# A change to a kernel

A Trainium2 kernel in raw Bass. Each change is traced through the code before it is run; then its result is given, and at the end why.

## The inputs

From the reference program:

~~~python
kernel_name = 'mk_conv_seq_d2_conv_nchw256_7ca1c2'
~~~

The reference program's inputs, by name, type and shape:

~~~text
x: float32 [4, 256, 64, 64]
L0_conv_w1: float32 [16, 256]
L0_conv_b1: float32 [16]
L1_conv_weights: float32 [256, 256, 3, 3]
L1_conv_gamma: float32 [256]
L1_conv_beta: float32 [256]
~~~

## The kernel

This version passes the check below. Parts that the changes do not touch are left out, as marked.

~~~python
from contextlib import ExitStack
import numpy as np
import concourse.bass as bass
from concourse import mybir
F32 = mybir.dt.float32
F32R = mybir.dt.float32r
BF16 = mybir.dt.bfloat16
I16 = mybir.dt.int16
ALU = mybir.AluOpType
ACT = mybir.ActivationFunctionType
AX = mybir.AxisListType
ds = bass.ds
NB, C, H, W = 4, 256, 64, 64
N = H * W
CT = C // 128
KF = 16
KE = 3 * KF
KS = KE + 2
S0 = 64
MT = N // 128
QC = 512
QT = QC // 128
CH = N // QC
NT = NB * CH
GM = 2
G = MT // GM
NG = NT * G
GW = GM * QC
SU = 2 * G
LAG = 24
RP = 3
SL = N // 512
FW = 512
FU = N // (2 * FW)
XP = 6
XB = 3
XG = MT // 4
DEN = 10.0
EPS = 1e-5
TAPS = 9
PW = W + 2
UR = 16
UN = H // UR
UP = UR // 2
VK = 4
VLEN = VK * CT * UP * PW
PADLEN = CT * (UR + 2) * PW
YX = VLEN - 3 * UR * W
def v_view(t):
    return t[:, 0:VLEN].rearrange("p (k c r w) -> p k c r w", k=VK, c=CT, w=PW)
def pad_view(t):
    return t[:, 0:PADLEN // 2].bitcast(BF16).rearrange("p (c r w) -> p c r w", c=CT, w=PW)
def load_x2(sp, x2d, b, to, sems):
    view = x2d.rearrange("(b t p n) -> b t p n", t=CT, p=128, n=N)
    per = UR * W
    for k in range(UN):
        for c in range(CT):
            sp.dma_start(to[:, c, k * per:(k + 1) * per], view[b, c, :, k * per:(k + 1) * per]
                         ).then_inc(sems[k], 16)
def sign_unit(nc, act, b, u, r, r_in, due, pads, signed, tiles=range(CT)):
    lo, hi = max(u * UR - 1, 0), min((u + 1) * UR + 1, H)
    for k in range(lo // UR, (hi - 1) // UR + 1):
        act.wait_ge(r_in[k], due)
    row = lo - (u * UR - 1)
    for c in tiles:
        nc.scalar.activation(pads[u % 2][:, c, row:row + hi - lo, 1:1 + W],
                             r[:, c, lo * W:hi * W].rearrange("p (h w) -> p h w", w=W),
                             ACT.Sign).then_inc(signed, 1)
def transform_unit(nc, pad, v, v_done):
    d = [pad[:, :, k:k + 2 * UP - 1:2, :] for k in range(4)]
    nc.gpsimd.tensor_tensor(v[:, 0], d[0], d[2], ALU.subtract)
    nc.gpsimd.tensor_tensor(v[:, 1], d[1], d[2], ALU.add)
    nc.gpsimd.tensor_tensor(v[:, 2], d[2], d[1], ALU.subtract)
    nc.gpsimd.tensor_tensor(v[:, 3], d[1], d[3], ALU.subtract).then_inc(v_done, 1)
def attention(nc, x, xt, w1r, cols, wn, wt, rd, x2d, T0, shared):
    xn, An, Bn, fw, tab, wk, al, sems = shared
    w_in, w_signed, wk_done, al_done, r0_in, pad_zero, signed, v_done, x2_stored = sems
    pads = [pad_view(fw), pad_view(tab)]
    V = [v_view(An), v_view(Bn)]
    sw = [xn[:, c, TAPS * C:TAPS * C * 3 // 2].bitcast(BF16).rearrange("p (t o) -> p t o", o=C) for c in range(CT)]
    with ExitStack() as ctx:
        def sb(name, shape, dt):
            return ctx.enter_context(nc.sbuf_tensor(name, shape, dt))
        def ps(name, shape, dt=F32):
            return ctx.enter_context(nc.psum_tensor(name, shape, dt))
        def sem(name):
            return ctx.enter_context(nc.semaphore(name))
        T = [T0, sb("T1", [128, N], F32R)]
        U = [sb(f"U{k}", [128, QC], F32R) for k in range(2)]
        xh = sb("xh", [128, MT, C], F32R)
        xl = sb("xl", [128, MT, C], F32R)
        P = sb("P", [128, 2, GW], F32)
# ... lines 93 to 96 left out
        R = sb("R", [128, QC], F32)
# ... lines 98 to 106 left out
        negm = sb("negm", [128, QT], F32)
        den = sb("den", [128, QT], F32)
        col = sb("col", [128, 2], F32)
        Fp = [xn[:, 1, k * FW:(k + 1) * FW] for k in range(2)]
        f1 = [xn[:, 1, (2 + k) * FW:(3 + k) * FW] for k in range(2)]
        hl = [xn[:, 1, (4 + k) * FW:(5 + k) * FW] for k in range(2)]
        w1s = xn[:, 1, 6 * FW:6 * FW + CT * 64].rearrange("p (c k) -> p c k", c=CT)
        xp = [t[:, k * 2048:(k + 1) * 2048].bitcast(F32).rearrange("p (c n) -> p c n", c=CT)
              for t in (An, Bn) for k in range(2)]
        xp += [t[:, 0:1024].rearrange("p (c n) -> p c n", c=CT) for t in (fw, tab)]
        landed = [wk[:, :, :, :, :].rearrange("p c k x o -> p (c k x o)")[
            :, m * 8 * C:(m + 1) * 8 * C].bitcast(F32).rearrange("p (k c) -> p k c", k=4) for m in range(XB)]
        acc_t = [ps(f"acct_{c}", [128, QC]) for c in range(CT)]
# ... lines 120 to 122 left out
        scw = ps("scw", [128, GW])
        sc = [scw[:, k * 512:(k + 1) * 512] for k in range(2)]
        wide = [scw, ee, accb]
        w1_in = sem("w1_in")
        col_in = sem("col_in")
        fill_done = sem("fill_done")
        xp_in = [sem(f"xp_in{k}") for k in range(XP)]
        f_filled = sem("f_filled")
        fp_done = sem("fp_done")
        f1_done = sem("f1_done")
        hl_done = sem("hl_done")
        ts_in = [sem(f"ts_in{k}") for k in range(2)]
        te_in = [sem(f"te_in{k}") for k in range(2)]
# ... lines 136 to 168 left out
        PA = G * (NT - 1)
        UH = LAG - 2
        def unit_count(v):
            return v + 1 - UH if v >= 2 * UH else v // 2 + 1
        def unit_at(v):
            t, w = divmod(v, SU)
            pair, half = divmod(w, 2)
            j, i = divmod(pair, QT)
            return t, 2 * j + half, i
        HEAD_F = {0: (0, 1, 2), 4: (3,)}
        HEAD_HL = {0: (0, 1), 2: (2,), 4: (3,)}
        steps = [divmod(n, G) for n in range(-LAG, NG)]
        xb = x.rearrange("(b t p n) -> b p t n", t=CT, p=128, n=N)
        def projected(t, g):
            b, q = divmod(t, CH)
            if t >= 0 and b < NB - 1 and 1 <= q <= FU and g == 5:
                return (b + 1) * FU + q - 1
            return None
        def part_groups(t):
            if t == NT - 1:
                return (1, 2, 3, 4, 5, 6)
            if t % CH == 0:
                return (2, 5, 8, 11, 12, 13)
            if t % CH == CH - 1:
                return (1, 2, 3, 6, 9, 12)
            return (1, 3, 5, 7, 12, 13)
        def split_at(t, g):
            b, q = divmod(t, CH)
            if t < 0 or q not in (0, CH - 1):
                return None
            n = g + (G if q == 0 else 0) - 3
            nxt = b if q == 0 else b + 1
            if n % 3 == 2 or not 0 <= n // 3 < XG or not 0 < nxt < NB:
                return None
            return 2 * (nxt * XG + n // 3) + n % 3
        block = ctx.enter_context(nc.Block())
        @block.sync
        def _(sp):
            def load_piece(s):
                if s >= XP:
                    sp.wait_ge(f_filled, 2 * ((s - XP) // 2 + 1))
                b, sl = divmod(s, SL)
                sp.dma_start(xp[s % XP], xb[b, :, :, sl * 512:(sl + 1) * 512]).then_inc(xp_in[s % XP], 16)
            def load_xt(m):
                if m >= XB:
                    sp.wait_ge(xl_done, 2 * (m - XB + 1))
                at = m * (4 * 128 * C)
                sp.dma_start(landed[m % XB].rearrange("p k c -> p (k c)"),
                             xt[at:at + 4 * 128 * C].rearrange("(p n) -> p n", p=128)).then_inc(xt_in[m % XB], 16)
            def load_res(t):
                b, q = divmod(t, CH)
                if t >= 2:
                    sp.wait_ge(x2_stored, 16 * (t - 1))
                sp.dma_start(xres[:, t % 2], xb[b, :, :, q * QC:(q + 1) * QC]).then_inc(xres_in[t % 2], 16)
            def f_rows(s):
                b, k = divmod(s, FU)
                if b >= 2:
                    sp.wait_ge(e_done, (b - 1) * CH * G)
                sp.wait_ge(hl_done, s + 1)
                for base, landed_in in ((S0, ts_in), (0, te_in)):
                    for j in range(2):
                        at = (2 * k + j) * 512
                        sp.dma_start(T[b % 2][base:base + KS, at:at + 512].bitcast(F32),
                                     hl[s % 2][j * S0:j * S0 + KS, :]).then_inc(landed_in[s % 2], 16)
            def scan_rows(t):
                b, q = divmod(t, CH)
                s = b * FU + q // 2
                if t < 2:
                    sp.wait_ge(hl_done, 1)
                else:
                    sp.wait_ge(ts_in[s % 2], 32 * (s // 2 + 1))
                if t >= 2:
                    sp.wait_ge(s_done, unit_count(SU * (t - 1) - 1))
                    sp.wait_ge(ue_in[t % 2], 16 * (t // 2))
                if t < 2:
                    src, row, s = hl[0], t * S0, slice(0, QC)
                else:
                    src, row, s = T[b % 2].bitcast(F32), S0, slice(q * QC, (q + 1) * QC)
                for to, at in ((0, 0), (1, 2), (2, 1)):
                    sp.dma_start(U[t % 2][S0 + to * KF:S0 + (to + 1) * KF, :].bitcast(F32),
                                 src[row + at * KF:row + (at + 1) * KF, s]).then_inc(us_in[t % 2], 16)
            def energy_rows(t):
                sp.wait_ge(us_in[t % 2], 48 * (t // 2 + 1))
                if t >= 2:
                    sp.wait_ge(e_done, G * (t - 1))
                sp.dma_start(U[t % 2][0:KE, :].bitcast(F32), U[t % 2][S0:S0 + KE, :].bitcast(F32)).then_inc(ue_in[t % 2], 16)
            def shift_rows(t):
                sp.wait_ge(row_done, t + 1)
                for j in range(4):
                    sp.dma_start(U[t % 2][KE:KS, :].bitcast(F32).rearrange("k (i c) -> k i c", i=QT)[
                        :, :, j * 32:(j + 1) * 32], rows_t[j * 32:j * 32 + 2 * QT, :]).then_inc(row_in, 16)
                if t >= 1:
                    sp.wait_ge(r_in, 16 * t)
                for j in range(4):
                    sp.dma_start(rd.rearrange("(i c) -> i c", i=QT)[:, j * 32:(j + 1) * 32],
                                 rows_t[j * 32 + 2 * QT:j * 32 + 3 * QT, :]).then_inc(rd_out, 16)
            def load_r(t):
                sp.wait_ge(rd_out, 64 * (t + 1))
                if t >= 1:
                    sp.wait_ge(top_done, CT * t)
                    sp.wait_ge(scaled, CT * t)
                sp.dma_start(R[:], rd.rearrange("(o n) -> o n", o=1).to_broadcast([128, QC])).then_inc(r_in, 16)
            def store_x2(t):
                b, q = divmod(t, CH)
                sp.wait_ge(x2_done, CT * (t + 1))
                sp.dma_start(x2d.rearrange("(b t p n) -> b p t n", t=CT, p=128, n=N)[b, :, :, q * QC:(q + 1) * QC],
                             xres[:, t % 2]).then_inc(x2_stored, 16)
            sp.dma_start(w1s, w1r.rearrange("(t p) k -> p t k", p=128)).then_inc(w1_in, 16)
            load_piece(0)
            load_piece(1)
            sp.dma_start(col[:], cols).then_inc(col_in, 16)
            for s in range(2, XP):
                load_piece(s)
            for s in range(XP, SL):
                load_piece(s)
            scan_rows(0)
            f_rows(0)
            scan_rows(1)
            for s in range(1, FU):
                f_rows(s)
                load_xt(s - 1)
            load_res(0)
            for t in range(-1, NT):
                b, q = divmod(t, CH)
                for g in range(G):
                    if g == 1 and 0 <= t + 1 < NT:
                        energy_rows(t + 1)
# ... lines 296 to 301 left out
                    if g == 2 and t >= 1:
                        load_res(t)
                    if g == 6 and t >= 0 and q < 4 and b < NB - 1:
                        for s in range(2):
                            load_piece((b + 1) * SL + q * 2 + s)
                    if g == 8 and t >= 0 and projected(t, 5) is not None:
                        f_rows(projected(t, 5))
                    if g == 9 and t + 3 < NT:
                        scan_rows(t + 3)
                    if g == 11 and 0 <= t + 1 < NT:
                        shift_rows(t + 1)
                    if t >= 0 and q == CH - 1 and b < NB - 1:
                        if g == 0:
# ... lines 315 to 320 left out
                    if t == NT - 3 and g == 13:
                        for c in range(CT):
                            sp.dma_start(xn[:, c, 0:TAPS * C], wt[c]).then_inc(w_in, 16)
                    if t == NT - 2 and g == 12:
                        sp.wait_ge(w_signed, CT)
                        for c in range(CT):
                            sp.dma_start(xn[:, c, 0:TAPS * C], wn[c]).then_inc(w_in, 16)
                    if t == NT - 1 and g == 2:
                        sp.wait_ge(al_done, CT)
# ... lines 330 to 332 left out
            store_x2(NT - 2)
            store_x2(NT - 1)
        @block.tensor
        def _(pe):
            held = [None]
            def project(s, bank):
                for k in range(2 * s, 2 * s + 2):
                    pe.wait_ge(xp_in[k % XP], 16 * (k // XP + 1))
                for c in range(CT):
                    for j in range(2):
                        mm = pe.matmul(bank[j * S0:(j + 1) * S0, 0:512], w1s[:, c, :], xp[(2 * s + j) % XP][:, c, :],
                                       start=c == 0, stop=c == CT - 1)
                        if c == CT - 1:
                            mm.then_inc(f_filled, 1)
            def energy(e, k):
                t, g = divmod(e, G)
                b = t // CH
                m = g * GM + k
                return pe.matmul(ee[:, k * QC:(k + 1) * QC], T[b % 2][0:KS, m * 128:(m + 1) * 128],
                                 U[t % 2][0:KS, :], start=True, stop=True)
            def scan(v):
                t, j, i = unit_at(v)
                if v // 2 >= UH + 1:
                    pe.wait_ge(bsum_done, unit_count(v - 2))
                elif v % 2 == 0:
                    pe.wait_ge(bsum_done, (UH - 1) // 3 * 3 + 1)
                pe.matmul(sc[v % 2], U[t % 2][S0:S0 + KE, i * 128:(i + 1) * 128],
                          T[t // CH % 2][S0:S0 + KE, j * 512:(j + 1) * 512], start=True, stop=True).then_inc(s_done, 1)
            def scan_wide(u):
                t, j, i = unit_at(2 * u)
                if u >= 3:
                    pe.wait_ge(bsum_done, u - 2)
                for k in range(2):
                    mm = pe.matmul(wide[u % 3][:, k * 512:(k + 1) * 512],
                                   U[t % 2][S0:S0 + KE, i * 128:(i + 1) * 128],
                                   T[t // CH % 2][S0:S0 + KE, (j + k) * 512:(j + k + 1) * 512], start=True, stop=True)
                mm.then_inc(s_done, 1)
            def attend(t, g, c, i, half):
                k, w, p = ((0, xh, Ph), (0, xl, Ph), (1, xh, Ph), (1, xl, Ph), (0, xh, Pl), (1, xh, Pl))[i]
                s = (t * G + g) % RP
                rows = slice(half * 64, (half + 1) * 64)
                to = (acc_t, acc_b)[half][c]
                return pe.matmul(to[:, :], w[rows, g * GM + k, c * 128:(c + 1) * 128], p[rows, s, k * QC:(k + 1) * QC],
                                 start=g == 0 and i == 0, stop=g == G - 1 and i == 5)
            pe.wait_ge(w1_in, 16)
            for t, g in steps:
# ... lines 379 to 381 left out
                for s in HEAD_F.get(u, ()):
                    if s >= 2:
                        pe.wait_ge(fp_done, s - 1)
                    project(s, acc_t[s % 2])
                if 0 <= e < NG:
                    if e > 0:
                        pe.wait_ge(p_done, e)
                    else:
                        pe.wait_ge(bsum_done, (UH - 2) // 3 * 3 + 2)
                    if e % (G * CH) == 0:
                        for k in range(2):
                            pe.wait_ge(te_in[k], 32 * (e // (G * CH) + 1) * FU // 2)
                    if held[0]:
                        pe.wait_ge(*held[0])
                        held[0] = None
                    if e % G == 0:
                        pe.wait_ge(ue_in[e // G % 2], 16 * (e // G // 2 + 1))
                        pe.wait_ge(row_in, 64 * (e // G + 1))
                if u < NG:
                    if u % G == 0:
                        pe.wait_ge(us_in[u // G % 2], 48 * (u // G // 2 + 1))
                    if u < G and u % 4 == 0:
                        pe.wait_ge(ts_in[u // 4 % 2], 32 * (u // 8 + 1))
                    elif u % (G * CH) == 0:
                        for k in range(2):
                            pe.wait_ge(ts_in[k], 32 * (u // (G * CH) + 1) * FU // 2)
                if 0 <= e < NG:
                    energy(e, 0)
                if u < UH:
                    scan_wide(u)
                elif u < NG:
                    scan(2 * u)
# ... lines 414 to 421 left out
                for c in range(CT):
                    if n >= 0:
# ... lines 424 to 426 left out
                        if n == 0 and c == 0:
                            pe.wait_ge(fp_done, FU)
                            pe.wait_ge(bsum_done, (UH - 3) // 3 * 3 + 3)
                        for i in range(6):
# ... lines 431 to 447 left out
        def _(act):
            def exps(e):
                act.wait_ge(e_done, e + 1)
                if e >= 2:
                    act.wait_ge(pl_done, e - 1)
                mm = nc.scalar.activation(P[:, e % 2, :], ee[:], ACT.Exp)
                if e < PA:
                    mm.then_inc(p_done, 1)
                else:
                    act.wait_ge(av_done, 2 * (e - RP + 1))
                    nc.scalar.activation(Ph[:, e % RP, :], ee[:], ACT.Exp).then_inc(p_done, 1)
            def block_sum(v, to):
                t, j, i = unit_at(v)
                w = j * QT + i
                act.wait_ge(nmax_done, unit_count(v))
                nc.scalar.activation(to, to, ACT.Exp, bias=nb[:, t % 2, w:w + 1],
                                     accum_out=bsum[:, t % 2, w:w + 1]).then_inc(bsum_done, 1)
            def copy_bottom(t, c):
                if c == 0:
                    act.wait_ge(acc_done, 2 * (t + 1))
                else:
                    act.wait_ge(av_done, 2 * G * (t + 1))
                if t > 0:
                    act.wait_ge(x2_done, CT * (t - 1) + c + 1)
                nc.scalar.copy(tb[:, c, :], acc_b[c][:]).then_inc(bot_done, 1)
            def copy_f(s, bank):
                act.wait_ge(f_filled, 2 * (s + 1))
                if s >= 2:
                    act.wait_ge(hl_done, s - 1)
                nc.scalar.activation(Fp[s % 2][0:S0 + KS, :], bank[0:S0 + KS, 0:512], ACT.Identity,
                                     bias=col[0:S0 + KS, 0:1]).then_inc(fp_done, 1)
            act.wait_ge(fill_done, 1)
            nc.scalar.activation(dd[:, 0:1], sr[:, 31:32], ACT.Exp)
            act.wait_ge(col_in, 16)
            for t, g in steps:
                n = t * G + g
                e, u = n + 2, n + LAG
# ... lines 485 to 504 left out
                if h is not None:
                    m, p = divmod(h, 2)
                    b, k = divmod(h, 2 * XG)
                    act.wait_ge(xt_in[m % XB], 16 * (m // XB + 1))
                    act.wait_ge(av_done, 2 * ((b * CH - 1) * G + k + 1))
                    nc.scalar.copy(xh[:, 2 * k:2 * k + 2, :], landed[m % XB][:, 2 * p:2 * p + 2, :]).then_inc(xh_done, 1)
                if t == NT - 2 and g in (8, 10):
# ... lines 512 to 517 left out
                    act.wait_ge(pad_zero, 2)
                    sign_unit(nc, act, 0, k, xn, r0_in, 32, pads, signed, (c,))
        @block.vector
        def _(dve):
            def split_f(s):
                dve.wait_ge(fp_done, s + 1)
                rows = slice(0, S0 + KS)
                nc.vector.tensor_copy(f1[s % 2][rows, :].bitcast(F32R), Fp[s % 2][rows, :]).then_inc(f1_done, 1)
                dve.wait_ge(f1_done, s + 1)
                if s >= 2:
                    dve.wait_ge(ts_in[s % 2], 32 * (s // 2))
                    dve.wait_ge(te_in[s % 2], 32 * (s // 2))
                if s == 2:
                    dve.wait_ge(us_in[0], 48)
                    dve.wait_ge(us_in[1], 48)
                nc.vector.scalar_tensor_tensor(hl[s % 2][rows, :].bitcast(F32R), f1[s % 2][rows, :], col[rows, 1:2],
                                               Fp[s % 2][rows, :], ALU.mult, ALU.add).then_inc(hl_done, 1)
            def block_max(v, of):
                t, j, i = unit_at(v)
                w = j * QT + i
                dve.wait_ge(s_done, unit_count(v))
                nc.vector.tensor_reduce(nb[:, t % 2, w:w + 1], of, AX.X, ALU.max,
                                        negate=True).then_inc(nmax_done, 1)
            def lower(e):
                if e < PA:
                    dve.wait_ge(ph_done, e + 1)
                else:
                    dve.wait_ge(p_done, e + 1)
                if e >= RP:
                    dve.wait_ge(av_done, 2 * (e - RP + 1))
                nc.vector.tensor_tensor(Pl[:, e % RP, :], P[:, e % 2, :], Ph[:, e % RP, :].bitcast(F32),
                                        ALU.subtract).then_inc(pl_done, 1)
            def scale_top(t, c):
                dve.wait_ge(r_in, 16 * (t + 1))
                if c == 0:
                    dve.wait_ge(acc_done, 2 * (t + 1))
                else:
                    dve.wait_ge(av_done, 2 * G * (t + 1))
                if t > 0:
                    dve.wait_ge(joined, CT * (t - 1) + c + 1)
                nc.vector.tensor_tensor(tc[:, c, :], acc_t[c][:], R[:], ALU.mult).then_inc(top_done, 1)
            def finish(c):
                t = NT - 1
# ... lines 561 to 571 left out
            def row_max(t):
                dve.wait_ge(nmax_done, unit_count(SU * (t + 1) - 1))
                if t > 0:
                    dve.wait_ge(stat_done, t)
                nc.vector.tensor_reduce(negm[:], nb[:, t % 2, :].rearrange("p (j i) -> p i j", i=QT), AX.X,
                                        ALU.min).then_inc(negm_done, 1)
                dve.wait_ge(negm_done, t + 1)
                nc.vector.tensor_copy(sh[:], negm[:]).then_inc(shift_h, 1)
                nc.vector.tensor_tensor(dd[:].rearrange("p (j i) -> p j i", i=QT),
                                        negm[:].rearrange("p (o i) -> p o i", o=1).to_broadcast([128, SL, QT]),
                                        nb[:, t % 2, :].rearrange("p (j i) -> p j i", i=QT),
                                        ALU.subtract).then_inc(dd_done, 1)
            def row_weights(t):
                dve.wait_ge(wg_done, t + 1)
                dve.wait_ge(bsum_done, unit_count(SU * (t + 1) - 1))
                nc.vector.scalar_tensor_tensor(wd[:], wg[:], DEN, bsum[:, t % 2, :], ALU.mult, ALU.mult
                                               ).then_inc(wd_done, 1)
                if t > 0:
                    dve.wait_ge(row_done, t)
                dve.wait_ge(shift_h, t + 1)
                nc.vector.tensor_copy(sr[:, 0:QT], sh[:].bitcast(F32))
                nc.vector.tensor_tensor(sr[:, QT:2 * QT], negm[:], sh[:].bitcast(F32), ALU.subtract)
            def row_sum(t):
                dve.wait_ge(wd_done, t + 1)
                nc.vector.tensor_reduce(den[:], wd[:].rearrange("p (j i) -> p i j", i=QT), AX.X,
                                        ALU.add).then_inc(den_done, 1)
                dve.wait_ge(den_done, t + 1)
                nc.vector.reciprocal(sr[:, 2 * QT:3 * QT], den[:]).then_inc(stat_done, 1)
                dve.wait_ge(stat_done, t + 1)
                if t > 0:
                    dve.wait_ge(row_in, 64 * t)
                    dve.wait_ge(rd_out, 64 * t)
                nc.vector.transpose(rows_t[:], sr[:]).then_inc(row_done, 1)
            def make_weights(c, part):
                rows = [sw[c][:, 3 * k:3 * k + 3, :] for k in range(3)]
                if part == 0:
                    dve.wait_ge(w_signed, c + 1)
                    dve.wait_ge(xl_done, 2 * NB * XG)
                    nc.vector.tensor_copy(wk[:, c, 0, :, :], rows[0])
                    nc.vector.tensor_copy(wk[:, c, 3, :, :], rows[2])
                    nc.vector.tensor_tensor(wk[:, c, 1, :, :], rows[0], rows[2], ALU.add).then_inc(outer_done, 1)
                if part == 1:
                    dve.wait_ge(outer_done, c + 1)
                    nc.vector.tensor_tensor(wk[:, c, 2, :, :], wk[:, c, 1, :, :], rows[1],
                                            ALU.subtract).then_inc(inner_done, 1)
                if part == 2:
                    dve.wait_ge(inner_done, c + 1)
                    last = nc.vector.tensor_tensor(wk[:, c, 1, :, :], wk[:, c, 1, :, :], rows[1], ALU.add)
                    if c == CT - 1:
                        last.then_inc(wk_done, 1)
            dve.wait_ge(col_in, 16)
            dve.wait_ge(fill_done, 3)
            for t, g in steps:
                n = t * G + g
                e, u = n + 2, n + LAG
                for s in HEAD_HL.get(u, ()):
                    split_f(s)
# ... lines 629 to 657 left out
            finish(1)
        @block.gpsimd
        def _(pool):
            nc.gpsimd.memset(sr[:], 0.0).then_inc(fill_done, 1)
            nc.gpsimd.memset(nb[:], 1e30).then_inc(fill_done, 1)
            nc.gpsimd.memset(bsum[:], 0.0).then_inc(fill_done, 1)
            def lower_x(h):
                m, p = divmod(h, 2)
                k = h % (2 * XG)
                tiles = slice(2 * k, 2 * k + 2)
                if m < XG:
                    pool.wait_ge(xt_in[m % XB], 16 * (m // XB + 1))
                    nc.gpsimd.tensor_copy(xh[:, tiles, :], landed[m % XB][:, 2 * p:2 * p + 2, :]).then_inc(xh_done, 1)
                pool.wait_ge(xh_done, h + 1)
                nc.gpsimd.tensor_tensor(xl[:, tiles, :], landed[m % XB][:, 2 * p:2 * p + 2, :],
                                        xh[:, tiles, :].bitcast(F32), ALU.subtract).then_inc(xl_done, 1)
            def round_p(e):
                pool.wait_ge(p_done, e + 1)
                if e >= RP:
                    pool.wait_ge(av_done, 2 * (e - RP + 1))
                nc.gpsimd.tensor_copy(Ph[:, e % RP, :], P[:, e % 2, :]).then_inc(ph_done, 1)
            def scale_bottom(t, c):
                pool.wait_ge(r_in, 16 * (t + 1))
                pool.wait_ge(bot_done, CT * t + c + 1)
                nc.gpsimd.tensor_tensor(tb[:, c, :], tb[:, c, :], R[:], ALU.mult).then_inc(scaled, 1)
            def join(t, c):
                pool.wait_ge(scaled, CT * t + c + 1)
                pool.wait_ge(top_done, CT * t + c + 1)
                nc.gpsimd.tensor_tensor(tb[:, c, :], tb[:, c, :], tc[:, c, :], ALU.add).then_inc(joined, 1)
            def add_x(t, c):
                pool.wait_ge(joined, CT * t + c + 1)
                pool.wait_ge(xres_in[t % 2], 16 * (t // 2 + 1))
                nc.gpsimd.tensor_tensor(xres[:, t % 2, c, :], tb[:, c, :], xres[:, t % 2, c, :],
                                        ALU.add).then_inc(x2_done, 1)
            for h in range(2 * XG):
                lower_x(h)
            for t, g in steps:
                n = t * G + g
                e = n + 2
                if 0 <= e < PA:
                    round_p(e)
                part = None
                if t >= 1 and g in part_groups(t):
                    part = part_groups(t).index(g)
                if part in (0, 1):
                    scale_bottom(t - 1, part)
                if part in (2, 4):
                    join(t - 1, part // 4)
                if part in (3, 5):
                    add_x(t - 1, part // 5)
                h = split_at(*divmod(n - 1, G))
                if h is not None:
                    lower_x(h)
                if t == NT - 2 and g == 4:
                    pool.wait_ge(f_filled, 2 * NB * FU)
                    for k in range(2):
                        nc.gpsimd.memset((fw, tab)[k][:], 0.0).then_inc(pad_zero, 1)
                if t == NT - 1 and g in (9, 12):
                    k = g // 3 - 3
                    pool.wait_ge(signed, CT * (k + 1))
                    transform_unit(nc, pads[k], V[k], v_done)
def convolution(nc, gb, x2d, out, shared):
    SLOT = (0, 1, 2, 0)
    PIECE = UR * W
    NU = NB * UN
    xn, An, Bn, fw, tab, wk, al, sems = shared
# ... lines 724 to 728 left out
    with ExitStack() as ctx:
        def sb(name, shape, dt):
            return ctx.enter_context(nc.sbuf_tensor(name, shape, dt))
        def sem(name):
            return ctx.enter_context(nc.semaphore(name))
        xr = [xn, sb("xr1", [128, CT, N], F32), sb("xr2", [128, CT, N], F32)]
        Yv = sb("Yv", [128, CT * NB * N + YX], I16)
        Y = [Yv[:, o * NB * N:(o + 1) * NB * N] for o in range(CT)]
        late = CT * NB * N - 3 * PIECE
        V = [v_view(An), v_view(Bn), v_view(Yv[:, late:late + VLEN].bitcast(BF16))]
# ... lines 739 to 747 left out
        pm = [[ctx.enter_context(nc.psum_tensor(f"pm{o}_{k}", [128, UP * W], F32)) for k in range(VK)]
# ... lines 749 to 770 left out
        SM = (lambda k, c: sm[:, k, c:c + 1])
        places = [(U, o) for U in range(NU - 3) for o in range(CT)]
        places += [(NU - 3, 0), (NU - 2, 0), (NU - 1, 0), (NU - 2, 1), (NU - 3, 1), (NU - 1, 1)]
        NP = len(places)
        LAST0 = NP - 4
        ORDER = (1, 2, 0, 3)
# ... lines 777 to 783 left out
        EARLY = 7
        POOLED = (0, 2, 3, 5, 6)
        @block.sync
        def _(sp):
            sp.dma_start(g2[:], gb).then_inc(g_in, 16)
            load_x2(sp, x2d, 1, xr[1], r_in[1])
            load_x2(sp, x2d, 2, xr[2], r_in[2])
            sp.wait_ge(signed, CT * UN)
            sp.wait_ge(x2_stored, 16 * NT)
            load_x2(sp, x2d, 3, xr[0], r_in[0])
            view = x2d.rearrange("(b t p n) -> b t p n", t=CT, p=128, n=N)
            def load_home(h):
                c, k = divmod(h, UN)
                sp.dma_start(homes[h], view[0, c, :, k * PIECE:(k + 1) * PIECE]).then_inc(home_in[h], 16)
            for n, (b, c, k, r) in enumerate(pieces):
                if n == 4:
                    sp.wait_ge(m_filled, (NP - 1) * VK)
                    load_home(0)
                    load_home(1)
                if n == 7:
                    sp.wait_ge(m_filled, NP * VK)
                    sp.wait_ge(r_pool, len(POOLED))
                    for h in range(2, 2 * UN):
                        load_home(h)
                if n in POOLED:
                    sp.wait_ge(r_pool, POOLED.index(n) + 1)
                else:
                    sp.wait_ge(r_dve, n + 1 - sum(m < n for m in POOLED))
                sp.dma_start(out[b, c * 128:(c + 1) * 128, k * PIECE:(k + 1) * PIECE], r).then_inc(stored, 16)
            sp.wait_ge(stored, 16 * len(pieces))
        @block.gpsimd
        def _(pool):
            nc.gpsimd.memset(none[:], 0.0).then_inc(none_done, 1)
            pool.wait_ge(none_done, 1)
            edges = 0
            for U in range(2, NU):
                u = U % UN
                if U == 2:
                    pool.wait_ge(x2_stored, 16 * NT)
                if U >= 3:
                    pool.wait_ge(m_filled, (U - 2) * (VK * CT))
                if u in (0, UN - 1):
                    pool.wait_ge(v_done, U - 1)
                if u == 0:
                    nc.gpsimd.tensor_tensor(pads[0][:, :, 0:1, :], none[:], none[:], ALU.add).then_inc(edge_done, 1)
                    edges += 1
                    pool.wait_ge(edge_done, edges)
                if u == UN - 1:
                    nc.gpsimd.tensor_tensor(pads[1][:, :, UR + 1:UR + 2, :], none[:], none[:],
                                            ALU.add).then_inc(edge_done, 1)
                    edges += 1
                    pool.wait_ge(edge_done, edges)
                pool.wait_ge(signed, U * CT + CT)
                transform_unit(nc, pads[u % 2], V[U % 3], v_done)
            for j, n in enumerate(POOLED):
                b, c, k, r = pieces[n]
                pool.wait_ge(shift_added, n + 1)
                pool.wait_ge(r_in[SLOT[b]][k], 64 if b == 3 else 32)
                nc.gpsimd.tensor_tensor(r, spare[j % 2], r, ALU.add).then_inc(r_pool, 1)
        @block.scalar
        def _(act):
            def copy_m(i):
                act.wait_ge(m_filled, VK * i + 1)
                if i >= 2:
                    act.wait_ge(half_done, 2 * (i - 1))
                nc.scalar.copy(m1[:, i % 2, :], pm[i % 2][1][:]).then_inc(m1_done, 1)
            def root(c):
                act.wait_ge(root_in, c + 1)
                nc.scalar.activation(SM(3, c), SM(2, c), ACT.Sqrt, bias=eps[:]).then_inc(root_done, 1)
            def add_shift(n):
                b, c, k, r = pieces[n]
                act.wait_ge(coef_done, c + 1)
                if n in POOLED:
                    j = POOLED.index(n)
                    act.wait_ge(v_done, NU)
                    if j >= 2:
                        act.wait_ge(r_pool, j - 1)
                    nc.scalar.activation(spare[j % 2], Y[c][:, b * N + k * PIECE:b * N + (k + 1) * PIECE], ACT.Identity,
                                         bias=SM(9, c), scale=SM(7, c)).then_inc(shift_added, 1)
                    return
                if b:
                    act.wait_ge(r_in[SLOT[b]][k], 64 if b == 3 else 32)
                else:
                    act.wait_ge(home_in[c * UN + k], 16)
                nc.scalar.activation(r, r, ACT.Identity, bias=SM(9, c)).then_inc(shift_added, 1)
            for i, (U, o) in enumerate(places):
                S = i // CT + 2
                if i % CT == 0 and S < NU:
                    b, u = divmod(S, UN)
                    act.wait_ge(v_done, S - 1)
                    sign_unit(nc, act, b, u, xr[SLOT[b]], r_in[SLOT[b]], 64 if b == 3 else 32, pads, signed)
                copy_m(i)
                if i == LAST0 + 1:
                    root(0)
                    for n in range(3):
                        add_shift(n)
                if i == LAST0 + 2:
                    for n in range(3, 6):
                        add_shift(n)
                if i == LAST0 + 3:
                    for n in range(6, 9):
                        add_shift(n)
            root(1)
            for n in range(9, len(pieces)):
                add_shift(n)
        @block.tensor
        def _(pe):
            pe.wait_ge(wk_done, 1)
            for i, (U, o) in enumerate(places):
                pe.wait_ge(v_done, U + 1)
                if i >= 2:
                    pe.wait_ge(y_done, i - 1)
                for k in ORDER:
                    for c in range(CT):
                        for dx in range(3):
                            mm = pe.matmul(pm[i % 2][k][:], wk[:, c, k, dx, o * 128:(o + 1) * 128],
                                           V[U % 3][:, k, c, :, dx:dx + W],
                                           start=c == 0 and dx == 0, stop=c == CT - 1 and dx == 2)
                    mm.then_inc(m_filled, 1)
        @block.vector
        def _(dve):
            nc.vector.memset(eps[:], EPS).then_inc(eps_done, 1)
            dve.wait_ge(al_done, CT)
            dve.wait_ge(g_in, 16)
            dve.wait_ge(eps_done, 1)
            count = [0]
            def then(ins):
                count[0] += 1
                ins.then_inc(step, 1)
                dve.wait_ge(step, count[0])
            then(nc.vector.tensor_scalar(sm[:, 0, :], al[:], 1.0 / (C * TAPS), None, ALU.mult))
            then(nc.vector.tensor_tensor(sm[:, 1, :], sm[:, 0, :], sm[:, 0, :], ALU.mult))
            then(nc.vector.tensor_tensor(sm[:, 5, :], sm[:, 0, :], g2[:, 0:2], ALU.mult))
            def output(i):
                U, o = places[i]
                p = pm[i % 2]
                rows = Y[o][:, U * PIECE:(U + 1) * PIECE].rearrange("p (r two w) -> p r two w", two=2, w=W)
                dve.wait_ge(m1_done, i + 1)
                dve.wait_ge(m_filled, i * VK + 2)
                nc.vector.tensor_tensor(plus[:], p[2][:], m1[:, i % 2, :], ALU.add).then_inc(half_done, 1)
                nc.vector.tensor_tensor(minus[:], m1[:, i % 2, :], p[2][:], ALU.subtract).then_inc(half_done, 1)
                dve.wait_ge(half_done, 2 * i + 2)
                dve.wait_ge(m_filled, i * VK + 3)
                nc.vector.scalar_tensor_tensor(
                    rows[:, :, 0, :], plus[:].rearrange("p (r w) -> p r w", w=W), 0.5,
                    p[0][:].rearrange("p (r w) -> p r w", w=W), ALU.mult, ALU.add)
                dve.wait_ge(m_filled, i * VK + 4)
                nc.vector.scalar_tensor_tensor(
                    rows[:, :, 1, :], minus[:].rearrange("p (r w) -> p r w", w=W), 0.5,
                    p[3][:].rearrange("p (r w) -> p r w", w=W), ALU.mult, ALU.subtract).then_inc(y_done, 1)
                dve.wait_ge(y_done, i + 1)
                for k in range(2):
                    at = U * PIECE + k * 512
                    nc.vector.bn_stats(st[:, o, U * 2 + k, :], Y[o][:, at:at + 512]).then_inc(stats_done, 1)
            def coefficients(c, seen):
                dve.wait_ge(stats_done, seen)
                nc.vector.bn_aggr(mv[:, c, :], st[:, c, :, :].rearrange("p a s -> p (a s)")).then_inc(aggregated, 1)
                dve.wait_ge(aggregated, c + 1)
                nc.vector.tensor_tensor(SM(2, c), SM(1, c), mv[:, c, 1:2], ALU.mult).then_inc(root_in, 1)
                dve.wait_ge(root_done, c + 1)
                then(nc.vector.reciprocal(SM(4, c), SM(3, c)))
                then(nc.vector.tensor_tensor(SM(7, c), SM(5, c), SM(4, c), ALU.mult))
                then(nc.vector.tensor_tensor(SM(8, c), SM(7, c), mv[:, c, 0:1], ALU.mult))
                nc.vector.tensor_tensor(SM(9, c), g2[:, 2 + c:3 + c], SM(8, c), ALU.subtract).then_inc(coef_done, 1)
            def scale_add(n):
                b, c, k, r = pieces[n]
                dve.wait_ge(shift_added, n + 1)
                nc.vector.scalar_tensor_tensor(r, Y[c][:, b * N + k * PIECE:b * N + (k + 1) * PIECE],
                                               SM(7, c), r, ALU.mult, ALU.add).then_inc(r_dve, 1)
            for i in range(NP):
                output(i)
                if i == LAST0:
                    coefficients(0, 2 * (LAST0 + 1))
                if i == LAST0 + 1:
                    scale_add(1)
                if i == LAST0 + 2:
                    scale_add(4)
            coefficients(1, 2 * NP)
            for n in range(EARLY, len(pieces)):
                scale_add(n)
def build(nc, x, xt, w1r, cols, wn, wt, gb, rd, x2d, out):
    with ExitStack() as ctx:
        def sb(name, shape, dt):
            return ctx.enter_context(nc.sbuf_tensor(name, shape, dt))
        def sem(name):
            return ctx.enter_context(nc.semaphore(name))
        with nc.sbuf_tensor("T0", [128, N], F32R) as T0:
            pass
        xn = sb("xn", [128, CT, N], F32)
# ... lines 973 to 983 left out
        convolution(nc, gb, x2d, out, shared)
def kernel(x, L0_conv_w1, L0_conv_b1, L1_conv_weights, L1_conv_gamma, L1_conv_beta):
    import concourse.bacc as bacc
    from concourse.bass_utils import run_bass_kernel_spmd as run
    f32 = np.float32
    w1, b1, w = (np.asarray(a) for a in (L0_conv_w1, L0_conv_b1, L1_conv_weights))
    w1r = np.zeros((C, 64), f32)
    cols = np.zeros((128, 2), f32)
    for r, low in enumerate((0, 1, 0)):
        w1r[:, r * KF:(r + 1) * KF] = w1.T
        for base in (0, S0):
            rows = slice(base + r * KF, base + (r + 1) * KF)
            cols[rows, 0] = b1
            cols[rows, 1] = -1.0 if low else 0.0
            cols[base + KE:base + KS, 0] = 1.0
    gb = np.concatenate([np.asarray(a).reshape(CT, 128).T for a in (L1_conv_gamma, L1_conv_beta)], axis=1)
    arrays = {
        "x": np.ascontiguousarray(np.asarray(x).reshape(-1)),
        "xt": np.ascontiguousarray(np.asarray(x).reshape(NB, C, XG, 4, 128).transpose(0, 2, 4, 3, 1).reshape(-1)),
        "w1r": w1r, "cols": cols,
        "wn": np.ascontiguousarray(w.reshape(CT, 128, C * TAPS)),
# ... lines 1005 to 1008 left out
    args = [nc.dram_tensor(n, a.shape, F32, kind="ExternalInput").ap() for n, a in arrays.items()]
    args.append(nc.dram_tensor("rd", (QC,), F32, kind="Internal").ap())
    args.append(nc.dram_tensor("x2", (NB * C * N,), F32, kind="Internal").ap())
    args.append(nc.dram_tensor("out", (NB, C, N), F32, kind="ExternalOutput").ap())
# ... lines 1013 to 1015 left out
~~~

## The check

Each version is built for the chip and then run in the instruction-level simulator with its race detector on. The run must end, and the outputs must be finite and agree with the reference within bounds. A version can fail by a data race, a semaphore race, a deadlock, NaN or inf, wrong values, a read of memory that it has not written, or a refusal by the build. The simulator fills memory that was never written with NaN and refuses most reads of bytes that still belong to an earlier tile.

## Change 1, to the kernel above

~~~diff
--- before.py
+++ after.py
@@ -31,7 +31,9 @@
 RP = 3
 SL = N // 512
 FW = 512
-FU = N // (2 * FW)
+FQ = 2 * KF
+FJ = 128 // FQ
+FU = N // (FJ * FW)
 XP = 6
 XB = 3
 XG = MT // 4
@@ -110,7 +112,7 @@
         Fp = [xn[:, 1, k * FW:(k + 1) * FW] for k in range(2)]
         f1 = [xn[:, 1, (2 + k) * FW:(3 + k) * FW] for k in range(2)]
         hl = [xn[:, 1, (4 + k) * FW:(5 + k) * FW] for k in range(2)]
-        w1s = xn[:, 1, 6 * FW:6 * FW + CT * 64].rearrange("p (c k) -> p c k", c=CT)
+        w1s = xn[:, 1, 6 * FW:6 * FW + CT * FQ].rearrange("p (c k) -> p c k", c=CT)
         xp = [t[:, k * 2048:(k + 1) * 2048].bitcast(F32).rearrange("p (c n) -> p c n", c=CT)
               for t in (An, Bn) for k in range(2)]
         xp += [t[:, 0:1024].rearrange("p (c n) -> p c n", c=CT) for t in (fw, tab)]
@@ -126,6 +128,7 @@
         w1_in = sem("w1_in")
         col_in = sem("col_in")
         fill_done = sem("fill_done")
+        ones_done = sem("ones_done")
         xp_in = [sem(f"xp_in{k}") for k in range(XP)]
         f_filled = sem("f_filled")
         fp_done = sem("fp_done")
@@ -175,14 +178,14 @@
             pair, half = divmod(w, 2)
             j, i = divmod(pair, QT)
             return t, 2 * j + half, i
-        HEAD_F = {0: (0, 1, 2), 4: (3,)}
-        HEAD_HL = {0: (0, 1), 2: (2,), 4: (3,)}
+        HEAD_F = {0: (0,), 4: (1,)}
+        HEAD_HL = {0: (0,), 4: (1,)}
         steps = [divmod(n, G) for n in range(-LAG, NG)]
         xb = x.rearrange("(b t p n) -> b p t n", t=CT, p=128, n=N)
         def projected(t, g):
             b, q = divmod(t, CH)
-            if t >= 0 and b < NB - 1 and 1 <= q <= FU and g == 5:
-                return (b + 1) * FU + q - 1
+            if t >= 0 and b < NB - 1 and q in (2, 4) and g == 5:
+                return (b + 1) * FU + q // 2 - 1
             return None
         def part_groups(t):
             if t == NT - 1:
@@ -206,7 +209,7 @@
         def _(sp):
             def load_piece(s):
                 if s >= XP:
-                    sp.wait_ge(f_filled, 2 * ((s - XP) // 2 + 1))
+                    sp.wait_ge(f_filled, FJ * ((s - XP) // FJ + 1))
                 b, sl = divmod(s, SL)
                 sp.dma_start(xp[s % XP], xb[b, :, :, sl * 512:(sl + 1) * 512]).then_inc(xp_in[s % XP], 16)
             def load_xt(m):
@@ -220,31 +223,33 @@
                 if t >= 2:
                     sp.wait_ge(x2_stored, 16 * (t - 1))
                 sp.dma_start(xres[:, t % 2], xb[b, :, :, q * QC:(q + 1) * QC]).then_inc(xres_in[t % 2], 16)
-            def f_rows(s):
+            def f_rows(s, base, landed_in):
                 b, k = divmod(s, FU)
                 if b >= 2:
                     sp.wait_ge(e_done, (b - 1) * CH * G)
+                if s == 0:
+                    sp.wait_ge(ones_done, 2)
                 sp.wait_ge(hl_done, s + 1)
-                for base, landed_in in ((S0, ts_in), (0, te_in)):
-                    for j in range(2):
-                        at = (2 * k + j) * 512
-                        sp.dma_start(T[b % 2][base:base + KS, at:at + 512].bitcast(F32),
-                                     hl[s % 2][j * S0:j * S0 + KS, :]).then_inc(landed_in[s % 2], 16)
+                for j in range(FJ):
+                    at = (FJ * k + j) * 512
+                    for row, rows in ((0, FQ), (FQ, KF)):
+                        sp.dma_start(T[b % 2][base + row:base + row + rows, at:at + 512].bitcast(F32),
+                                     hl[s % 2][j * FQ:j * FQ + rows, :]).then_inc(landed_in[s % 2], 16)
             def scan_rows(t):
                 b, q = divmod(t, CH)
-                s = b * FU + q // 2
+                s = b * FU + q // FJ
                 if t < 2:
                     sp.wait_ge(hl_done, 1)
                 else:
-                    sp.wait_ge(ts_in[s % 2], 32 * (s // 2 + 1))
+                    sp.wait_ge(ts_in[s % 2], 32 * FJ * (s // 2 + 1))
                 if t >= 2:
                     sp.wait_ge(s_done, unit_count(SU * (t - 1) - 1))
                     sp.wait_ge(ue_in[t % 2], 16 * (t // 2))
                 if t < 2:
-                    src, row, s = hl[0], t * S0, slice(0, QC)
+                    src, row, s = hl[0], t * FQ, slice(0, QC)
                 else:
                     src, row, s = T[b % 2].bitcast(F32), S0, slice(q * QC, (q + 1) * QC)
-                for to, at in ((0, 0), (1, 2), (2, 1)):
+                for to, at in ((0, 0), (1, 0), (2, 1)):
                     sp.dma_start(U[t % 2][S0 + to * KF:S0 + (to + 1) * KF, :].bitcast(F32),
                                  src[row + at * KF:row + (at + 1) * KF, s]).then_inc(us_in[t % 2], 16)
             def energy_rows(t):
@@ -282,11 +287,14 @@
             for s in range(XP, SL):
                 load_piece(s)
             scan_rows(0)
-            f_rows(0)
+            f_rows(0, S0, ts_in)
+            load_xt(0)
             scan_rows(1)
-            for s in range(1, FU):
-                f_rows(s)
-                load_xt(s - 1)
+            load_xt(1)
+            f_rows(1, S0, ts_in)
+            load_xt(2)
+            for s in range(FU):
+                f_rows(s, 0, te_in)
             load_res(0)
             for t in range(-1, NT):
                 b, q = divmod(t, CH)
@@ -305,7 +313,9 @@
                         for s in range(2):
                             load_piece((b + 1) * SL + q * 2 + s)
                     if g == 8 and t >= 0 and projected(t, 5) is not None:
-                        f_rows(projected(t, 5))
+                        f_rows(projected(t, 5), S0, ts_in)
+                    if g == 13 and t >= 0 and projected(t, 5) is not None:
+                        f_rows(projected(t, 5), 0, te_in)
                     if g == 9 and t + 3 < NT:
                         scan_rows(t + 3)
                     if g == 11 and 0 <= t + 1 < NT:
@@ -336,11 +346,11 @@
         def _(pe):
             held = [None]
             def project(s, bank):
-                for k in range(2 * s, 2 * s + 2):
+                for k in range(FJ * s, FJ * s + FJ):
                     pe.wait_ge(xp_in[k % XP], 16 * (k // XP + 1))
                 for c in range(CT):
-                    for j in range(2):
-                        mm = pe.matmul(bank[j * S0:(j + 1) * S0, 0:512], w1s[:, c, :], xp[(2 * s + j) % XP][:, c, :],
+                    for j in range(FJ):
+                        mm = pe.matmul(bank[j * FQ:(j + 1) * FQ, 0:512], w1s[:, c, :], xp[(FJ * s + j) % XP][:, c, :],
                                        start=c == 0, stop=c == CT - 1)
                         if c == CT - 1:
                             mm.then_inc(f_filled, 1)
@@ -390,7 +400,7 @@
                         pe.wait_ge(bsum_done, (UH - 2) // 3 * 3 + 2)
                     if e % (G * CH) == 0:
                         for k in range(2):
-                            pe.wait_ge(te_in[k], 32 * (e // (G * CH) + 1) * FU // 2)
+                            pe.wait_ge(te_in[k], 32 * FJ * (e // (G * CH) + 1))
                     if held[0]:
                         pe.wait_ge(*held[0])
                         held[0] = None
@@ -400,11 +410,11 @@
                 if u < NG:
                     if u % G == 0:
                         pe.wait_ge(us_in[u // G % 2], 48 * (u // G // 2 + 1))
-                    if u < G and u % 4 == 0:
-                        pe.wait_ge(ts_in[u // 4 % 2], 32 * (u // 8 + 1))
+                    if u in (0, G // FU):
+                        pe.wait_ge(ts_in[u // (G // FU)], 32 * FJ)
                     elif u % (G * CH) == 0:
                         for k in range(2):
-                            pe.wait_ge(ts_in[k], 32 * (u // (G * CH) + 1) * FU // 2)
+                            pe.wait_ge(ts_in[k], 32 * FJ * (u // (G * CH) + 1))
                 if 0 <= e < NG:
                     energy(e, 0)
                 if u < UH:
@@ -471,11 +481,10 @@
                     act.wait_ge(x2_done, CT * (t - 1) + c + 1)
                 nc.scalar.copy(tb[:, c, :], acc_b[c][:]).then_inc(bot_done, 1)
             def copy_f(s, bank):
-                act.wait_ge(f_filled, 2 * (s + 1))
+                act.wait_ge(f_filled, FJ * (s + 1))
                 if s >= 2:
                     act.wait_ge(hl_done, s - 1)
-                nc.scalar.activation(Fp[s % 2][0:S0 + KS, :], bank[0:S0 + KS, 0:512], ACT.Identity,
-                                     bias=col[0:S0 + KS, 0:1]).then_inc(fp_done, 1)
+                nc.scalar.activation(Fp[s % 2], bank[:, 0:512], ACT.Identity, bias=col[:, 0:1]).then_inc(fp_done, 1)
             act.wait_ge(fill_done, 1)
             nc.scalar.activation(dd[:, 0:1], sr[:, 31:32], ACT.Exp)
             act.wait_ge(col_in, 16)
@@ -521,17 +530,16 @@
         def _(dve):
             def split_f(s):
                 dve.wait_ge(fp_done, s + 1)
-                rows = slice(0, S0 + KS)
-                nc.vector.tensor_copy(f1[s % 2][rows, :].bitcast(F32R), Fp[s % 2][rows, :]).then_inc(f1_done, 1)
+                nc.vector.tensor_copy(f1[s % 2].bitcast(F32R), Fp[s % 2]).then_inc(f1_done, 1)
                 dve.wait_ge(f1_done, s + 1)
                 if s >= 2:
-                    dve.wait_ge(ts_in[s % 2], 32 * (s // 2))
-                    dve.wait_ge(te_in[s % 2], 32 * (s // 2))
+                    dve.wait_ge(ts_in[s % 2], 32 * FJ * (s // 2))
+                    dve.wait_ge(te_in[s % 2], 32 * FJ * (s // 2))
                 if s == 2:
                     dve.wait_ge(us_in[0], 48)
                     dve.wait_ge(us_in[1], 48)
-                nc.vector.scalar_tensor_tensor(hl[s % 2][rows, :].bitcast(F32R), f1[s % 2][rows, :], col[rows, 1:2],
-                                               Fp[s % 2][rows, :], ALU.mult, ALU.add).then_inc(hl_done, 1)
+                nc.vector.scalar_tensor_tensor(hl[s % 2].bitcast(F32R), f1[s % 2], col[:, 1:2], Fp[s % 2],
+                                               ALU.mult, ALU.add).then_inc(hl_done, 1)
             def block_max(v, of):
                 t, j, i = unit_at(v)
                 w = j * QT + i
@@ -619,6 +627,8 @@
                     last = nc.vector.tensor_tensor(wk[:, c, 1, :, :], wk[:, c, 1, :, :], rows[1], ALU.add)
                     if c == CT - 1:
                         last.then_inc(wk_done, 1)
+            for k in range(2):
+                nc.vector.memset(T[k][FQ:KS, :].bitcast(F32), 1.0).then_inc(ones_done, 1)
             dve.wait_ge(col_in, 16)
             dve.wait_ge(fill_done, 3)
             for t, g in steps:
@@ -709,7 +719,7 @@
                 if h is not None:
                     lower_x(h)
                 if t == NT - 2 and g == 4:
-                    pool.wait_ge(f_filled, 2 * NB * FU)
+                    pool.wait_ge(f_filled, FJ * NB * FU)
                     for k in range(2):
                         nc.gpsimd.memset((fw, tab)[k][:], 0.0).then_inc(pad_zero, 1)
                 if t == NT - 1 and g in (9, 12):
@@ -987,15 +997,14 @@
     from concourse.bass_utils import run_bass_kernel_spmd as run
     f32 = np.float32
     w1, b1, w = (np.asarray(a) for a in (L0_conv_w1, L0_conv_b1, L1_conv_weights))
-    w1r = np.zeros((C, 64), f32)
+    w1r = np.zeros((C, FQ), f32)
     cols = np.zeros((128, 2), f32)
-    for r, low in enumerate((0, 1, 0)):
-        w1r[:, r * KF:(r + 1) * KF] = w1.T
-        for base in (0, S0):
-            rows = slice(base + r * KF, base + (r + 1) * KF)
+    for low in range(2):
+        w1r[:, low * KF:(low + 1) * KF] = w1.T
+        for j in range(FJ):
+            rows = slice(j * FQ + low * KF, j * FQ + (low + 1) * KF)
             cols[rows, 0] = b1
-            cols[rows, 1] = -1.0 if low else 0.0
-            cols[base + KE:base + KS, 0] = 1.0
+            cols[rows, 1] = -1.0 * low
     gb = np.concatenate([np.asarray(a).reshape(CT, 128).T for a in (L1_conv_gamma, L1_conv_beta)], axis=1)
     arrays = {
         "x": np.ascontiguousarray(np.asarray(x).reshape(-1)),
~~~

### Trace

1. Hunks in order.
- Constants: FQ = 32, FJ = 4, and FU goes from 4 to 4096/(4·512) = 2.
- `w1s` narrows to CT·32 columns of `xn[:, 1]`.
- Semaphore `ones_done` is new.
- `HEAD_F`, `HEAD_HL` and `projected` now run two projections a batch.
- `load_piece` changes its `f_filled` threshold.
- `f_rows` takes `base, landed_in`, reads `hl`, writes `T`, and issues eight DMAs a call.
- `scan_rows` changes its wait and its source rows.
- The sync prologue is reordered, and the loop calls `f_rows` at g == 8 (ts) and g == 13 (te).
- `project` writes four 32-partition blocks of a PSUM bank.
- The PE waits on `te_in` and `ts_in` change.
- `copy_f` and `split_f` cover 128 partitions.
- The Vector queue gains two memsets of `T[k][32:50]`.
- The Pool's `f_filled` threshold is now written `FJ * NB * FU`.
- The host arrays `w1r` and `cols` are rebuilt.

2. Host layout. `w1r` is (256, 32): columns 0-15 and 16-31 both hold w1.T. For each j in 0..3, `cols` rows 32j..32j+15 get b1 and -0.0, and rows 32j+16..32j+31 get b1 and -1.0. In `split_f` the first kind gives Fp + f1·(-0) = Fp, rounded on the F32R write, and the second gives Fp - f1. So each block of `hl` is 16 high rows, then 16 low rows. All 128 rows of `col` are defined, so the wider `copy_f` reads nothing unset. `w1s` ends at 3072 + 64 = 3136 of 4096 columns.

3. Row layout in T. `((0, FQ), (FQ, KF))` copies 32 rows (high, low) to base+0..31, then 16 rows (high) to base+32..47. T is therefore high, low, high. Before, the w1r order (0,1,0) gave the same. In U, `((0, 0), (1, 0), (2, 1))` gives high, high, low. The products are high·high, low·high, high·low, as before.

4. Ones rows. Who writes T rows 48 and 49 now? `energy` reads `T[b % 2][0:KS]`. The memset covers partitions 32..49 of both T tensors with 1.0, and the te DMA overwrites only 32..47. `scan` reads 64..111 and needs no ones. The memset starts at partition 32 and spans 18 rows, inside one quadrant. Rows 48 and 49 are never rewritten while T is in use. T0's bytes are reused by `xn`, plausibly `xn[:, 0]`, and the printed load into `xn[:, c, 0:TAPS * C]` is at t = 29, in batch 3, which uses T1. Batch 2 was T0's last use.

5. Ordering of the memsets. Can the te DMA into T[32:48] race the memset? `sp.wait_ge(ones_done, 2)` stands in `f_rows` for s == 0, the first call of all, and later calls follow on the same queue, so their DMAs are issued after both memsets completed. The PE reads rows 48 and 49 after `te_in`, whose DMAs were issued behind that wait. The ordering is complete. `ones_done` has one incrementing engine, and its only wait asks for the total.

6. Is a value written through `.bitcast(F32)` acceptable under an F32R matmul? 1.0 is exact in any rounding. DMAs already write T through the same bitcast, though a memset is a compute producer. The Trainium skill does not say that a producer must round; this stays as build risk.

7. `project` in PSUM. Outputs are `bank[32j:32j+32, 0:512]` with M = 32. The Trainium skill's tensor-engine page allows output start partitions 0/32/64/96. The loop is c outer, j inner, so four groups are open in one bank. Does a start clear a neighbour's bits? The skill's PSUM page makes the zero region bank × written quadrants, and each group has its own quadrant. No group loses its sum. Each project gives 4 increments of `f_filled`, matching `FJ * (s + 1)` in `copy_f`.

8. Head, by hand. PE at u = 0 runs project(0) on pieces 0-3. Act copies it, Vector makes hl 1. Sync has issued pieces 0-5, and pieces 6 and 7 wait `f_filled` ≥ 4·(0//4+1) = 4, given by project(0). scan_rows(0) needs `hl_done` 1. f_rows(0, S0) gives `ts_in[0]` = 8·16 = 128. PE waits 32·4 = 128 at u = 0, then scans.

At u = 4, project(1) uses pieces 4-7, all issued by then. f_rows(1, S0) waits `hl_done` 2. Nothing in between on sync depends on later PE work: load_xt(0..2) have m < XB, and scan_rows(1) needs only `hl_done` 1. PE waits `ts_in[1]` ≥ 128 at u = 8, where unit_at(16) gives j = 4, columns 2048 on, exactly what s = 1 holds. For u = 0..7 the columns are 0..2047, which s = 0 holds. No cycle appears.

9. scan_rows(1) takes `hl[0]` rows 32..63, the j = 1 block, columns 512..1023 of the batch: chunk 1. For t = 2, s = 0 and the wait is `ts_in[0]` ≥ 128; for t = 4, s = 1. For t = 8, s = 2 and the wait is 256; it is issued at t = 5.

10. te rows in the head. Both f_rows(s, 0, te_in) run before load_res(0). PE at e = 0 waits 128·1 on both. The next writer of `hl[0]` is split_f(2), which waits `ts_in[0]` and `te_in[0]` ≥ 128 and both `us_in` ≥ 48, so all three readers of `hl[0]` are finished. split_f(3) waits 128 on index 1, and split_f(4) waits 256. No later f_rows can contribute to these counts early, because it waits `hl_done` s+1.

11. Steady state. `projected`: t = 2 gives s = 2, t = 4 gives s = 3; t = 18 and 20 give 6 and 7. Pieces: t = 0 loads 8, 9; t = 1 loads 10, 11; project(2) at t = 2, g = 5 uses 8-11. t = 2 loads 12, 13 and t = 3 loads 14, 15, before project(3) at t = 4. Piece 12 replaces piece 6: the wait is 4·(6//4+1) = 8, project(1). Piece 14 replaces 8: the wait is 12, project(2), already at t = 2. Piece 15 replaces 9, also 12. Piece 16 replaces 10 and waits 12. Slot 5: piece 11 replaces 5, wait 8. All are satisfiable and cover the old reader.

12. Does a batch's T arrive before use? Batch 1 scans start at u = 128, n = 104, t = 6; ts rows were issued at t = 2 and 4. Energies e = 128 wait `te_in` 256 on both, issued at t = 2 and 4, g = 13. Overwriting T[0] for batch 2 waits `e_done` ≥ 128, all of batch 0's energies; batch 0's scans precede those on PE. For batch 3 the wait is 256.

13. Other counts. The Pool waits `FJ * NB * FU` = 32, and 8 projects × 4 = 32. `pe.wait_ge(fp_done, FU)` is now 2, the two head copies from acc_t, before the first accumulation there. The in-loop bank, the copy and the split positions are in lines left out; they take s and g from `projected`, whose g is still 5, and `fp_done` still counts one per s.

14. The riskiest new access is the PE read of T rows 48 and 49, closed by `sp.wait_ge(ones_done, 2)` plus the `te_in` wait. The next is the rewrite of `hl`, closed by the paired `ts_in`/`te_in` waits of 32·FJ·(s//2). No printed line leads to a failure. What remains is the F32 memset under an F32R operand, and unseen lines. A pass is forecast.

Verdict before the run: it passes the check (chance of passing: 80 in 100).

### Result

The version passed the check. It also gave the right result on a Trainium2 chip.

## Why change 1 passed

A near version failed with a data race:

~~~text
RaceCondition: Serialization hazard (Pool instruction with Q7 core 2 writing SBUF partitions 32-47 then Pool instruction with Q7 core 0 writing SBUF partitions 32-47): the earlier instruction is Pool instruction #7 and engine Pool is only synchronized with Pool instructions through #4 when the current instruction issues; two Q7 cores both reading, or both writing, the same 16 SBUF partitions at the same time can corrupt data and hang the Pool engine (seen on trn2 hardware). Make the Pool engine wait for the earlier instruction's completion before it issues the current one.
Earlier instruction:
[cut]
~~~

From that version to this one:

~~~diff
--- before.py
+++ after.py
@@ -129,4 +129,5 @@
         col_in = sem("col_in")
         fill_done = sem("fill_done")
+        ones_done = sem("ones_done")
         xp_in = [sem(f"xp_in{k}") for k in range(XP)]
         f_filled = sem("f_filled")
@@ -228,5 +229,5 @@
                     sp.wait_ge(e_done, (b - 1) * CH * G)
                 if s == 0:
-                    sp.wait_ge(fill_done, 5)
+                    sp.wait_ge(ones_done, 2)
                 sp.wait_ge(hl_done, s + 1)
                 for j in range(FJ):
@@ -400,5 +401,5 @@
                     if e % (G * CH) == 0:
                         for k in range(2):
-                            pe.wait_ge(te_in[k], 32 * (e // (G * CH) + 1) * FU // 2)
+                            pe.wait_ge(te_in[k], 32 * FJ * (e // (G * CH) + 1))
                     if held[0]:
                         pe.wait_ge(*held[0])
@@ -410,9 +411,9 @@
                     if u % G == 0:
                         pe.wait_ge(us_in[u // G % 2], 48 * (u // G // 2 + 1))
-                    if u < G and u % 4 == 0:
-                        pe.wait_ge(ts_in[u // 4 % 2], 32 * (u // 8 + 1))
+                    if u in (0, G // FU):
+                        pe.wait_ge(ts_in[u // (G // FU)], 32 * FJ)
                     elif u % (G * CH) == 0:
                         for k in range(2):
-                            pe.wait_ge(ts_in[k], 32 * (u // (G * CH) + 1) * FU // 2)
+                            pe.wait_ge(ts_in[k], 32 * FJ * (u // (G * CH) + 1))
                 if 0 <= e < NG:
                     energy(e, 0)
@@ -627,4 +628,6 @@
                     if c == CT - 1:
                         last.then_inc(wk_done, 1)
+            for k in range(2):
+                nc.vector.memset(T[k][FQ:KS, :].bitcast(F32), 1.0).then_inc(ones_done, 1)
             dve.wait_ge(col_in, 16)
             dve.wait_ge(fill_done, 3)
@@ -669,6 +672,4 @@
             nc.gpsimd.memset(nb[:], 1e30).then_inc(fill_done, 1)
             nc.gpsimd.memset(bsum[:], 0.0).then_inc(fill_done, 1)
-            for k in range(2):
-                nc.gpsimd.memset(T[k][FQ:KS, :].bitcast(F32), 1.0).then_inc(fill_done, 1)
             def lower_x(h):
                 m, p = divmod(h, 2)
~~~

The change needs 1.0 in rows 48 and 49 of both T tensors, because `f_rows` no longer copies ones from `hl`. The easiest place to break is the engine that writes them. Here it is Vector: `nc.vector.memset(T[k][FQ:KS, :].bitcast(F32), 1.0).then_inc(ones_done, 1)`. Sync holds the first row copies into T with `sp.wait_ge(ones_done, 2)`, and the matmul follows through `te_in`.

The near version issued the same memset from `nc.gpsimd`, directly behind whole-tensor memsets such as `bsum[:]`, with no wait between. Q7 cores are counted from the operand's start partition. An operand starting at 0 gives partitions 32-47 to core 2; `T[k][FQ:KS]` starts at 32 and gives them to core 0. The message names exactly this: core 2, then core 0, both writing 32-47, with Pool synchronized only through #4. Instruction #7 is likely the `bsum` memset; the shown text does not name it. That the memories differ does not help.

The deciding rule comes from the message: two Q7 cores may not both write the same 16 partitions unordered. The skill's GPSIMD page supports it: consecutive Pool instructions are no barrier between cores. Moving the memsets to Vector removes the offset Pool operand; the Pool compute operands printed here start at partition 0. The diff also raises the PE's `te_in` and `ts_in` thresholds, which in the near version were too low (32 at the first energy, where eight DMAs bring 128). The message does not concern those waits, but this version needed that repair too.

The trace in hindsight. The forecast was right. Steps 4 and 5 decided it: who writes the ones rows, and `sp.wait_ge(ones_done, 2)` before any row copy into T. Steps 7 to 13 recount correctly, including 128 and 256 for `ts_in` and `te_in`, and, in step 13, 32 for `f_filled`.

The trace has a gap: it never asked why the memset sits on Vector, nor compared Pool start partitions, which is where the near version broke. Step 13 rests partly on left-out lines, and step 4's "plausibly `xn[:, 0]`" is a guess about placement. The result settles the doubt of step 6: the F32 memset under an F32R matmul operand builds and gives right values.

To carry over. When a change adds a fill of a partition slice that does not start at 0, check its engine: on Pool, map Q7 cores from the operand's start partition and look for a neighbouring Pool instruction with another start and no wait between. Then check that the fill's completion is waited for before copies or matmuls use those rows.
